# A change to a kernel

A Trainium2 kernel in raw Bass for eight cores. Each change is traced through the code before it is run; then its result is given, and at the end why.

## The inputs

From the reference program:

~~~python
kernel_name = 'mk_seq_postln_d1_jaxref_r8_e93d8a'
~~~

The reference program's inputs, by name, type and shape, before any split over the cores:

~~~text
L0_attn_x: float32 [2, 2048, 128]
L0_attn_W_in: float32 [128, 512]
L0_attn_conv_w: float32 [256, 1, 4]
L0_attn_conv_b: float32 [256]
L0_attn_W_x: float32 [256, 33]
L0_attn_A_log: float32 [256, 16]
L0_attn_D_param: float32 [256]
L0_attn_dt_bias: float32 [256]
L0_attn_W_out: float32 [256, 128]
L0_ffn_w_gate: float32 [352, 128]
L0_ffn_w_up: float32 [352, 128]
L0_ffn_w_down: float32 [128, 352]
~~~

## The kernel

This version passes the check below. Parts that the changes do not touch are left out, as marked.

~~~python
from contextlib import ExitStack
import concourse.bass as bass
from concourse import mybir
F32 = mybir.dt.float32
BF16 = mybir.dt.bfloat16
ALU = mybir.AluOpType
ACT = mybir.ActivationFunctionType
AX_X = mybir.AxisListType.X
P = 128
DM = 128
NH = 2
DI = NH * P
NS = 16
NTAP = 4
HALO = NTAP - 1
FI = 352
FJ = -(-FI // P)
FP = FJ * P
QB = 16
WCOLS = 2 * FP + FI
EPS = 1e-5
LOGIT_MAX = 40.0
MAGIC = float(2 ** 22)
LEAST = 1.5 * MAGIC
SHRINK = 1.0 - 2.0 ** -22
N_CORES = 8
T = 512
N_PRE_T = 3 * T
LEN = (T, 2 * T, T)
N_PRE = len(LEN) - 1
SEG = N_PRE
OFF = tuple(sum(LEN[:c]) for c in range(N_PRE + 1))
PIECES = tuple(n // T for n in LEN)
ALL_T = sum(LEN)
TT = T // P
GROUPS = tuple((t, t + 1) for t in range(TT))
Q_FIRST = tuple(lo * FI // QB for lo, _ in GROUPS)
VEC_STATES = ((0, 3, 8, 12), (1, 3, 8, 11, 14))
AT_TAPS = 0
AT_SEG_TAPS = 0
AT_Z = 4
AT_R = (4, 6)
AT_BC = (6, 7)
AT_LESS = (9, 9)
AT_LESS2 = (9, 11)
AT_SILU = (8, 7)
AT_DT = (11, 10)
AT_HIGH = (11, 9)
AT_MID = (12, 12)
AT_THIRD = (15, 13)
AT_CLAMP = (6, 7)
AT_SOFTPLUS = (7, 9)
AT_LAG = 10
AT_U = (11, 11)
AT_ZERO = 8
AT_TURN = 14
AT_KEEP = 1
FFN_ORDER = (0, 1, 2, 0, 0, 3, 1, 1, 2, 2, 0, 0, 3, 0, 0, 3, 1, 1, 0, 1, 0, 1, 0, 2, 3, 2, 1, 2,
             1, 2, 1, 3, 3, 2, 3, 2, 2, 0, 3, 0, 3, 0, 3, 0, 1, 0, 1, 1, 1, 2, 1, 2, 0, 2, 3, 0,
             3, 0, 3, 2, 1, 2, 1, 3, 1, 3, 2, 2, 3, 2, 3, 3, 0, 1, 0, 1, 2, 2, 3, 3, 3)
N_WEIGHT = 8
N_WIDE = N_WEIGHT // 2
N_BROW = 2
N_CROW = 3
N_PROD = 3
N_H = 3
V_PROD = ((NS - 2, 1), (NS - 1, 0), (NS - 1, 1))
N_SPLIT = 3
ROWS = N_SPLIT * 2 * NS
LOOK = 2
LAG = 2
C_LATE = 1
WARM_UP = 9
WARM_HEAD = 20
WARM_X = (16, 0, 0, 0)
WARM_H = (4, 2, 2, 0)
QSTEPS = 8
Q_ABS = 5
PACK = {}
for _name, _width in (("conv_b", NH), ("dt_bias", NH), ("D", NH), ("valid", N_PRE_T // T), ("A_log", NH * NS),
                      ("W_x", NH * (2 * NS + 1)), ("eye", P), ("pick", 2 * NS)):
    PACK[_name] = (sum(w for _, w in PACK.values()), _width)
PACK_COLS = sum(w for _, w in PACK.values())
def is_vec(c, s):
    return s in VEC_STATES[c]
def drives(c, s, half=NH - 1):
    done = sum(t < s + (half == NH - 1) for t in VEC_STATES[c]) * PIECES[c]
    return sum(len(VEC_STATES[b]) * PIECES[b] for b in range(c)) + done + (half < NH - 1)
def weighed(c, s, half=NH - 1):
    done = sum(t not in VEC_STATES[c] for t in range(s + (half == NH - 1))) * PIECES[c]
    return sum((NS - len(VEC_STATES[b])) * PIECES[b] for b in range(c)) + done + (half < NH - 1)
def sums(c, s, half=NH - 1):
    return NH * (c * NS + s) + half + 1
def last_vec(c, s):
    return max(((b, t) for b in range(N_PRE) for t in VEC_STATES[b] if (b, t) < (c, s)), default=None)
def mamba_ffn_program(nc, x_pre, x_seg, x_rows, pack, taps, w_in_d, w_out_d, w_ffn, out):
    ctx = ExitStack()
    with ctx:
        def sb(name, shape, dt=F32):
            return ctx.enter_context(nc.sbuf_tensor(name, shape, dt))
        def bank(name):
            return ctx.enter_context(nc.psum_tensor(name, [P, T], F32))
        def sem(name):
            return ctx.enter_context(nc.semaphore(name))
        packed = sb("packed", [P, PACK_COLS])
        def param(name, *shape):
            at, width = PACK[name]
            t = packed[:, at:at + width]
            return t.rearrange("p (h n) -> p h n", h=NH) if shape else t
        conv_bias, dt_b, d_skip, valid, ident, pick = (param(n) for n in ("conv_b", "dt_bias", "D", "valid", "eye", "pick"))
        a_log, w_x = param("A_log", NH), param("W_x", NH)
# ... lines 112 to 115 left out
        a_neg = sb("a_neg", [P, NH, NS])
# ... lines 117 to 126 left out
        xc = sb("xc", [P, NH, ALL_T])
        silu_z = sb("silu_z", [P, NH, T])
        pick_row = sb("pick_row", [ROWS, 2 * NS], BF16)
        neg_eye = sb("neg_eye", [(N_SPLIT - 1) * 2 * NS, 2 * NS], BF16)
        bc_rest = sb("bc_rest", [4 * NS, T])
        bc_parts = sb("bc_parts", [ROWS, ALL_T], BF16)
        dt = sb("dt", [P, NH, ALL_T])
        u = sb("u", [P, NH, ALL_T])
        lag = sb("lag", [P, NH, 1 + N_PRE_T])
        weight = sb("weight", [P, N_WEIGHT, NH * T])
        acc = sb("acc", [P, N_PRE, NH, NS])
        h0 = sb("h0", [P, NH, NS])
        y_gated = sb("y_gated", [P, NH, T])
        x_res = sb("x_res", [P, TT, DM])
        stats = sb("stats", [P, 2, TT, 6])
        mean_var = sb("mean_var", [P, 2, TT, 2])
        rstd = sb("rstd", [P, 2, TT])
        shift = sb("shift", [P, 2, TT])
        x1 = sb("x1", [P, TT, DM])
        x1_q = sb("x1_q", [P, TT, DM])
        x1_qt = sb("x1_qt", [P, T])
        gate = sb("gate", [P, TT, FI])
        hid = sb("hid", [P, TT, FI])
        w_raw = gate[:, :, :].rearrange("p t f -> p (t f)")[:, 0:WCOLS]
        w_quant = hid[:, :, :].rearrange("p t f -> p (t f)")[:, 0:3 * FP]
# ... lines 152 to 157 left out
        q_m = sb("q_m", [P, TT * FI])
        def tokens(c, piece=None):
            if piece is None:
                return slice(OFF[c], OFF[c] + LEN[c])
            return slice(OFF[c] + piece * T, OFF[c] + (piece + 1) * T)
        def h_at(s, halves):
            return lag[:, halves, s % N_H * T:(s % N_H + 1) * T]
        def prod_at(s, halves):
            return dt[:, halves, s % N_PROD * T:(s % N_PROD + 1) * T]
        def c_row_at(s):
            return xc[:, 0, s % N_CROW * T:(s % N_CROW + 1) * T]
        def weight_at(c, s, half):
            if PIECES[c] == 2:
                return weight[:, s % N_WIDE * 2 + half]
            return weight[:, s % N_WEIGHT, half * T:(half + 1) * T]
        kd_banks = ctx.enter_context(nc.psum_tensor("kd_banks", [P, 4, T], F32))
        row_banks = ctx.enter_context(nc.psum_tensor("row_banks", [P, 4, T], F32))
        def wide(banks, first):
            return banks[:, first:first + 2].rearrange("p b t -> p (b t)")
        d_banks = kd_banks[:, 2:4]
        d_bank = [kd_banks[:, 2 + half] for half in range(NH)]
# ... lines 179 to 186 left out
        def piece_of(bank, piece):
            return bank[:, piece * T:(piece + 1) * T]
        def row_bank(c, s):
            return wide(row_banks, (s + 1) % N_BROW * 2) if PIECES[c] == 2 else b_bank[s % N_BROW]
        seg_b_bank, seg_c_bank = b_bank[2:4], b_bank[0:2]
        y_bank = k_bank
        tile_first, tile_second = (*d_bank, *seg_c_bank), (*seg_b_bank, *k_bank)
        first_banks, second_banks = ([banks[lo:hi] for lo, hi in GROUPS] for banks in (tile_first, tile_second))
        def tile_at(banks, g, first=0):
            n = GROUPS[g][1] - GROUPS[g][0]
            return banks[:, first * n * P:(first + 1) * n * P]
# ... lines 198 to 236 left out
        dt_ready = sem("dt_ready")
        lag_ready = sem("lag_ready")
        u_ready = sem("u_ready")
        b_rep = sem("b_rep")
        drive_done = sem("drive_done")
        w_ready = sem("w_ready")
        z_weighted = sem("z_weighted")
        acc_done = sem("acc_done")
        h0_step = sem("h0_step")
        sb_rep = sem("sb_rep")
        sc_rep = sem("sc_rep")
        sdrive_ready = sem("sdrive_ready")
        c_ready = sem("c_ready")
        h_ready = sem("h_ready")
        prod_ready = sem("prod_ready")
        v_prod_ready = sem("v_prod_ready")
        summed = sem("summed")
        y_ready = sem("y_ready")
        out_done = [sem(f"out_done{p}") for p in range(len(GROUPS))]
        bn = [[sem(f"bn{i}_{p}") for p in range(len(GROUPS))] for i in range(2)]
        mv = [[sem(f"mv{i}_{p}") for p in range(len(GROUPS))] for i in range(2)]
        var = [[sem(f"var{i}_{p}") for p in range(len(GROUPS))] for i in range(2)]
        shift_ready = [[sem(f"shift_ready{i}_{p}") for p in range(len(GROUPS))] for i in range(2)]
        rstd_ready = [[sem(f"rstd_ready{i}_{p}") for p in range(len(GROUPS))] for i in range(2)]
        normed = [[sem(f"normed{i}_{p}") for p in range(len(GROUPS))] for i in range(2)]
        qx = [sem(f"qx{p}") for p in range(len(GROUPS))]
        qx_turned = [sem(f"qx_turned{p}") for p in range(len(GROUPS))]
        qxt = [sem(f"qxt{p}") for p in range(len(GROUPS))]
        gate_done = [sem(f"gate_done{t}") for t in range(TT)]
        gate_ready = [sem(f"gate_ready{t}") for t in range(TT)]
# ... lines 267 to 276 left out
        def _(sp):
            first = T + HALO
            for half in range(NH):
                at = slice(half * P, (half + 1) * P)
                sp.dma_start(w_in[:, at], w_in_d[:, at]).then_inc(conv_loaded[half], 16)
                sp.dma_start(taps_bc[:, at, :], taps[:, at, :].broadcast_to([P, P, NTAP])).then_inc(conv_loaded[half], 16)
                if half == 0:
                    sp.dma_start(pre_t[:, 0:first], x_pre[:, 0:first]).then_inc(first_loaded, 16)
                    sp.dma_start(packed[:, :], pack).then_inc(loaded, 16)
            sp.dma_start(w_raw[:, :], w_ffn).then_inc(ffn_loaded, 16)
            sp.dma_start(w_out[:, :, :], w_out_d).then_inc(ffn_loaded, 16)
            sp.dma_start(pre_t[:, first:], x_pre[:, first:]).then_inc(x_loaded, 16)
            sp.dma_start(seg_t[:, :], x_seg).then_inc(x_loaded, 16)
            sp.dma_start(w_in[:, DI:], w_in_d[:, DI:]).then_inc(x_loaded, 16)
            sp.dma_start(x_res[:, :, :], x_rows.rearrange("(t p) d -> p t d", p=P)).then_inc(res_loaded, 16)
            for (lo, hi), last_norm in zip(GROUPS, normed[1]):
                sp.wait_ge(last_norm, hi - lo)
                sp.dma_start(out[lo * P:hi * P, :].rearrange("(t p) d -> p t d", p=P),
                             out_rows[:, lo:hi]).then_inc(stored, 16)
            sp.wait_ge(stored, 16 * len(GROUPS))
        @block.tensor
        def _(pe):
# ... lines 299 to 321 left out
            def z(half):
                pe.wait_ge(acc_done, sums(*last_vec(1, AT_Z + 1)))
                mm(d_bank[half], w_in[:, DI + half * P:DI + (half + 1) * P], seg_t[:, HALO:HALO + T],
                   start=True, stop=True).then_inc(z_done, 1)
            def r(c, piece):
                if c == 0:
                    pe.wait_ge(loaded, 16)
                pe.wait_ge(xc_ready, (c + 1) * NH)
                for half in range(NH):
                    last = mm(piece_of(r_bank[c], piece), w_x[:, half, 2 * NS:2 * NS + 1].broadcast_to([P, P]),
                              xc[:, half, tokens(c, piece)], start=half == 0, stop=half == NH - 1)
                last.then_inc(r_done, 1)
            def bc(c, piece):
                if c == 0:
                    pe.wait_ge(w_valid_ready, 1)
                for half in range(NH):
                    by = w_x[:, half, 0:2 * NS] if c == SEG else w_valid[:, OFF[c] // T + piece, half]
                    last = mm(piece_of(bc_bank[c], piece)[0:2 * NS], by, xc[:, half, tokens(c, piece)],
                              start=half == 0, stop=half == NH - 1)
                last.then_inc(bc_done, 1)
            def less(c, part):
                if c == 1 and part == 1:
                    pe.wait_ge(neg_ready, 1)
                pe.wait_ge(bc_part, (c - 1) * (N_SPLIT - 1) + part + 1)
                taken = slice((part - 1) * 2 * NS, part * 2 * NS)
                for piece in range(PIECES[c]):
                    last = mm(piece_of(bc_bank[c], piece)[0:2 * NS], neg_eye[taken, :], bc_parts[taken, tokens(c, piece)],
                              start=False, stop=True, skip_group_check=True)
                last.then_inc(rest_done, 1)
            def row_read(c, s):
                if is_vec(c, s):
                    pe.wait_ge(drive_done, drives(c, s))
                else:
                    pe.wait_ge(acc_done, sums(c, s))
            def stay_warm(bank, products):
                last = None
                for _ in range(products):
                    last = mm(bank, zeros[:, 0:P], zeros[:, 0:bank.shape[-1]], start=True, stop=True)
                return last
            def zero_r():
                pe.wait_ge(dt_ready, 2 * NH)
                for piece in range(PIECES[1]):
                    last = stay_warm(piece_of(zero_bank[1], piece), 1)
                last.then_inc(d_zeroed, 1)
            def row(c, s):
                if s == 0:
                    pe.wait_ge(bc_ready, c + 1)
# ... lines 369 to 381 left out
            def turn_weights(n):
                pe.wait_ge(wq, QSTEPS)
                if n == 0:
                    pe.wait_ge(dt_ready, (SEG + 1) * NH)
                if n == 1:
                    pe.wait_ge(bc_ready, SEG + 1)
                if n == 2:
                    pe.wait_ge(w_kept, 1)
                for j in range(FJ):
                    last = turn(k_bank[n % 2][:, j * P:(j + 1) * P],
                                w_quant[:, (n * FJ + j) * P:(n * FJ + j + 1) * P], ident)
                last.then_inc(w_turned, 1)
# ... lines 394 to 420 left out
            for s in range(NS):
                if s + N_BROW < NS:
                    row(1, s + N_BROW)
                if s == AT_SEG_TAPS: conv(SEG, 0, 0, range(0, 2))
                if s == AT_SEG_TAPS + 1: conv(SEG, 0, 0, range(2, 4))
                if s == AT_SEG_TAPS + 2: conv(SEG, 1, 0, range(0, 2))
                if s == AT_SEG_TAPS + 3: conv(SEG, 1, 0, range(2, 4))
                if s == AT_Z:
                    z(0)
                    z(1)
                if s == AT_R[1]: r(SEG, 0)
                if s == AT_BC[1]: bc(SEG, 0)
                if s == AT_LESS[1]: less(SEG, 1)
                if s == AT_LESS2[1]: less(SEG, 2)
                if s == AT_TURN:
                    for part in range(3):
                        turn_weights(part)
            def seg_rows(s):
                for banks, first, at, read, reads, done in ((seg_b_bank, 0, s, sdrive_ready, NH, sb_rep),
                                                            (seg_c_bank, 2, NS + s, c_ready, 1, sc_rep)):
                    if s < 2:
                        row_read(N_PRE - 1, NS - N_BROW + first // 2)
                    else:
                        pe.wait_ge(read, (s - 1) * reads)
                    mm(banks[s % 2][:, :], pick_row[:, at:at + 1].broadcast_to([ROWS, P]), bc_parts[:, tokens(SEG)],
                       start=True, stop=True).then_inc(done, 1)
            def skip():
                pe.wait_ge(w_kept, 3)
                pe.wait_ge(skip_ready, 1)
                for half in range(NH):
                    mm(y_bank[half][:, :], skip_diag[:, half], xc[:, half, tokens(SEG)], start=True, stop=False)
            def add(s, half):
                if (s, half) in V_PROD:
                    pe.wait_ge(v_prod_ready, V_PROD.index((s, half)) + 1)
                else:
                    pe.wait_ge(prod_ready, s + 1)
                mm(y_bank[half][:, :], ident, prod_at(s, half), start=False,
                   stop=s == NS - 1).then_inc(summed, 1)
            def out_proj(g):
                pe.wait_ge(y_ready, g + 1)
                pe.wait_ge(h_ready, NH * NS)
                pe.wait_ge(c_ready, NS)
                mm(out_at[g], ident, x_res[:, g], start=True, stop=False)
                for half in range(NH):
                    last = mm(out_at[g], y_gated[:, half, g * P:(g + 1) * P], w_out[:, half], start=False,
                              stop=half == NH - 1)
                last.then_inc(out_done[g], 1)
            def turn_qx(g):
                lo, hi = GROUPS[g]
                pe.wait_ge(qx[g], QSTEPS)
                for t in range(lo, hi):
                    last = turn(turn_x_at[g][:, (t - lo) * P:(t - lo + 1) * P], x1_q[:, t], ident)
                last.then_inc(qx_turned[g], 1)
            def gate_proj(g):
                lo, hi = GROUPS[g]
                pe.wait_ge(qxt[g], 1)
                for t in range(lo, hi):
                    mm(gate_at[g][t - lo], x1_qt[:, t * P:(t + 1) * P], gate_t[:, 0:FI],
                       start=True, stop=True).then_inc(gate_done[t], 1)
            def up_proj(g):
                lo, hi = GROUPS[g]
                pe.wait_ge(sdrive_ready, NH * NS)
                pe.wait_ge(y_ready, len(GROUPS))
                for t in range(lo, hi):
                    mm(up_at[g][t - lo], x1_qt[:, t * P:(t + 1) * P], up_t[:, 0:FI],
                       start=True, stop=True).then_inc(up_done[t], 1)
            def add_x1(g):
                pe.wait_ge(hid_ready[g], 1)
                mm(down_at[g], ident, x1[:, g], start=True, stop=False)
            def turn_qh(g):
                pe.wait_ge(qh[g], QSTEPS)
                for j in range(FJ):
                    last = turn(turn_h_at[g][:, j * P:(j + 1) * P], hid_q[:, g, j * P:(j + 1) * P], ident)
                last.then_inc(qh_turned[g], 1)
            def down(g):
                pe.wait_ge(qht[g], 1)
                for j in range(FJ):
                    last = mm(down_at[g], hid_qt[:, j, g * P:(g + 1) * P], down_t[:, j], start=False, stop=j == FJ - 1)
                last.then_inc(down_done[g], 1)
            pe.wait_ge(bc_ready, SEG + 1)
            for s in range(LOOK):
                seg_rows(s)
# ... lines 503 to 514 left out
            for g in range(len(GROUPS)):
                out_proj(g)
            pe.wait_ge(y_ready, len(GROUPS))
            stay_warm(second_banks[-1][-1][:, :], WARM_X[0])
            turn_qx(0)
# ... lines 520 to 542 left out
        def _(act):
            fn = nc.scalar.activation
            def exp_tables():
                nc.scalar.preload_act_table_set("natural_log_exp_and_others")
            exp_tables()
            act.wait_ge(loaded, 16)
            fn(a_neg[:, :, :], a_log, ACT.Exp).then_inc(a_done, 1)
            act.wait_ge(a_done, 1)
            nc.scalar.mul(a_neg[:, :, :], a_neg[:, :, :], -1.0).then_inc(a_done, 1)
            def silu_x(c, half):
                act.wait_ge(conv_done[half], c + 1)
                fn(xc[:, half, tokens(c)], conv_bank[c][half], ACT.Silu, bias=conv_bias[:, half:half + 1]).then_inc(xc_ready, 1)
            def silu_of_z(half):
                act.wait_ge(z_done, half + 1)
                fn(silu_z[:, half], d_bank[half], ACT.Silu).then_inc(z_ready, 1)
            def take_bc(c, part):
                if part == 0:
                    act.wait_ge(bc_done, sum(PIECES[0:c + 1]))
                else:
                    act.wait_ge(rest_done, (c - 1) * (N_SPLIT - 1) + part)
                nc.scalar.copy(bc_parts[part * 2 * NS:(part + 1) * 2 * NS, tokens(c)],
                               bc_bank[c][0:2 * NS]).then_inc(bc_part if part < N_SPLIT - 1 else bc_ready, 1)
            def log_exp(c):
                e = [dt[:, half, tokens(c)] for half in range(NH)]
                for half in range(NH):
                    act.wait_ge(v_ready, c * NH + half + 1)
                    fn(e[half], e[half], ACT.Exp).then_inc(sp_exp, 1)
                for half in range(NH):
                    act.wait_ge(sp_exp, c * NH + half + 1)
                    fn(e[half], e[half], ACT.Ln, bias=1.0).then_inc(sp_ln, 1)
            def weights(c, s):
                if c == 0 and s >= N_WEIGHT:
                    act.wait_ge(acc_done, sums(0, s - N_WEIGHT))
                if c == 1 and s < N_WIDE:
                    act.wait_ge(acc_done, sums(0, NS - N_WEIGHT + 2 * s + 1))
                if c == 1 and s >= N_WIDE:
                    act.wait_ge(acc_done, sums(1, s - N_WIDE))
                for half in range(NH):
                    if s == 0:
                        act.wait_ge(lag_ready, c * NH + half + 1)
                    fn(weight_at(c, s, half), lag[:, half, tokens(c)], ACT.Exp,
                       scale=a_neg[:, half, s:s + 1]).then_inc(w_ready, 1)
            def keep_weights(n):
                act.wait_ge(w_turned, n + 1)
                to = (gate_t[:, :], up_t[:, :], down_t[:, :, :].rearrange("p j d -> p (j d)"))[n]
                nc.scalar.copy(to, k_bank[n % 2][:, 0:FP]).then_inc(w_kept, 1)
            silu_x(0, 0)
            act.wait_ge(wq, Q_ABS - 1)
            fn(q_m[:, 0:WCOLS], q_n[:, 0:WCOLS], ACT.Abs, scale=MAGIC).then_inc(wq, 1)
            silu_x(0, 1)
            nc.scalar.copy(pick_row[:, :], pick[0:ROWS, :]).then_inc(pick_ready, 1)
            exp_tables()
            log_exp(0)
            act.wait_ge(bc_high, 1)
            nc.scalar.copy(bc_parts[2 * NS:4 * NS, tokens(0)], bc_rest[2 * NS:4 * NS, 0:LEN[0]]).then_inc(bc_mid, 1)
            act.wait_ge(a_done, 2)
            for c in range(N_PRE):
                for s in range(NS):
# ... lines 601 to 610 left out
                        log_exp(n)
                    if s == AT_HIGH[c]: take_bc(n, 0)
                    if s == AT_MID[c]: take_bc(n, 1)
                    if s == AT_THIRD[c]: take_bc(n, 2)
            def seg_step(s):
                if s == 0:
                    act.wait_ge(dt_ready, (SEG + 1) * NH)
                if s < N_WEIGHT:
                    act.wait_ge(acc_done, sums(N_PRE - 1, NS - N_WIDE + s // 2))
                else:
                    act.wait_ge(h_ready, NH * (s - N_WEIGHT + 1))
                for half in range(NH):
                    fn(weight_at(SEG, s, half), dt[:, half, tokens(SEG)], ACT.Exp,
                       scale=a_neg[:, half, s:s + 1]).then_inc(w_ready, 1)
            def take_c(s):
                act.wait_ge(sc_rep, s + 1)
                if s >= N_CROW:
                    act.wait_ge(prod_ready, s - N_CROW + 1)
                nc.scalar.copy(c_row_at(s), seg_c_bank[s % 2][:, :]).then_inc(c_ready, 1)
            def norm_apply(g, which):
                act.wait_ge(rstd_ready[which][g], 1)
                act.wait_ge(shift_ready[which][g], 1)
                rows, to = ((out_at, x1), (down_at, out_rows))[which]
                fn(to[:, g], rows[g], ACT.Identity, bias=shift[:, which, g:g + 1],
                   scale=rstd[:, which, g:g + 1]).then_inc(normed[which][g], 1)
            def magnitude(q, n, to):
                act.wait_ge(q, Q_ABS - 1)
                fn(to, n, ACT.Abs, scale=MAGIC).then_inc(q, 1)
            def abs_x(g):
                at = slice(Q_FIRST[g] * QB, Q_FIRST[g] * QB + DM)
                magnitude(qx[g], q_n[:, at], q_m[:, at])
            def abs_h(g):
                at = slice(Q_FIRST[g] * QB, Q_FIRST[g] * QB + FI)
                magnitude(qh[g], q_n[:, at], q_m[:, at])
            def keep_qx(g):
                act.wait_ge(qx_turned[g], 1)
                nc.scalar.copy(x1_qt[:, g * P:(g + 1) * P], turn_x_at[g]).then_inc(qxt[g], 1)
            def silu_gate(g):
                act.wait_ge(gate_done[g], 1)
                fn(gate[:, g], gate_at[g][0], ACT.Silu).then_inc(gate_ready[g], 1)
            def keep_qh(g):
                act.wait_ge(qh_turned[g], 1)
                nc.scalar.copy(hid_qt[:, :, g * P:(g + 1) * P],
                               turn_h_at[g].rearrange("p (j t) -> p j t", t=P)).then_inc(qht[g], 1)
            for s in range(NS):
                seg_step(s)
                if s == AT_KEEP:
                    for part in range(3):
                        keep_weights(part)
                if s >= C_LATE:
                    take_c(s - C_LATE)
            nc.scalar.preload_act_table_set("silu_and_others")
            for s in range(NS - C_LATE, NS):
                take_c(s)
            norm_apply(0, 0)
            norm_apply(1, 0)
            abs_x(0)
            norm_apply(2, 0)
            norm_apply(3, 0)
            abs_x(1)
            keep_qx(0)
            abs_x(2)
            silu_gate(0)
            keep_qx(1)
            abs_x(3)
            silu_gate(1)
# ... lines 677 to 690 left out
            norm_apply(2, 1)
        def quantise(engine, ops, step, q, src, tiles, width, dst, first=0):
            blocks = tiles * width // QB
            n_, m_ = (t[:, first * QB:(first + blocks) * QB] for t in (q_n, q_m))
            scale, inv = (t[:, first:first + blocks] for t in (q_scale, q_inv))
            def spread(t):
                return t.unsqueeze(2).broadcast_to([P, blocks, QB])
            def by_block(t):
                return t.rearrange("p (b k) -> p b k", k=QB)
            if step > 1:
                engine.wait_ge(q, step - 1)
            if step == 1:
                ops.tensor_reduce(scale, by_block(src), AX_X, ALU.max, apply_absolute_value=True).then_inc(q, 1)
            if step == 2:
                ops.tensor_scalar(scale, scale, 1.0 / 6.0, 1e-12, ALU.mult, ALU.max).then_inc(q, 1)
            if step == 3:
                ops.reciprocal(inv, scale).then_inc(q, 1)
            if step == 4:
                ops.scalar_tensor_tensor(by_block(n_), by_block(src), SHRINK, spread(inv), ALU.mult,
                                         ALU.mult).then_inc(q, 1)
            if step == 6:
                ops.scalar_tensor_tensor(n_, m_, LEAST, n_, ALU.max, ALU.subtract).then_inc(q, 1)
            if step == 7:
                ops.scalar_tensor_tensor(n_, m_, LEAST, n_, ALU.max, ALU.subtract).then_inc(q, 1)
            if step == 8:
                ops.tensor_tensor(dst, n_.rearrange("p (t b k) -> p t b k", t=tiles, k=QB),
                                spread(scale).rearrange("p (t b) k -> p t b k", t=tiles), ALU.mult).then_inc(q, 1)
        def quantise_hid(engine, ops, g, step):
            lo, hi = GROUPS[g]
            if step == 1:
                for t in range(lo, hi):
                    engine.wait_ge(hid_ready[t], 1)
            quantise(engine, ops, step, qh[g], hid[:, lo:hi].rearrange("p t f -> p (t f)"), hi - lo, FI,
                     hid_q[:, lo:hi, 0:FI].rearrange("p t (b k) -> p t b k", k=QB), Q_FIRST[g])
        @block.vector
        def _(vec):
            V = nc.vector
            def quantise_weights(step):
                if step == 1:
                    vec.wait_ge(ffn_loaded, 16 * n_ffn_loads)
                quantise(vec, V, step, wq, w_raw, 1, WCOLS, w_quant[:, 0:WCOLS].rearrange("p (t b k) -> p t b k", t=1, k=QB))
            def quantise_x1(g, step):
                lo, hi = GROUPS[g]
                if step == 1:
                    vec.wait_ge(normed[0][g], hi - lo)
                quantise(vec, V, step, qx[g], x1[:, lo:hi].rearrange("p t d -> p (t d)"), hi - lo, DM,
                         x1_q[:, lo:hi].rearrange("p t (b k) -> p t b k", k=QB), Q_FIRST[g])
            def clamp(c):
                vec.wait_ge(r_done, sum(PIECES[0:c + 1]))
                for half in range(NH):
                    V.tensor_scalar(dt[:, half, tokens(c)], r_bank[c], dt_b[:, half:half + 1], LOGIT_MAX,
                                    ALU.add, ALU.min).then_inc(v_ready, 1)
            def softplus(c):
                for half in range(NH):
                    vec.wait_ge(sp_ln, c * NH + half + 1)
                    V.scalar_tensor_tensor(dt[:, half, tokens(c)], r_bank[c], dt_b[:, half:half + 1],
                                           dt[:, half, tokens(c)], ALU.add, ALU.max).then_inc(dt_ready, 1)
            def run_lag(c):
                if c == 0:
                    vec.wait_ge(lag0_ready, 1)
                vec.wait_ge(d_zeroed, c + 1)
                for half in range(NH):
                    vec.wait_ge(dt_ready, c * NH + half + 1)
                    if c > 0:
                        vec.wait_ge(lag_ready, (c - 1) * NH + half + 1)
                    V.tensor_tensor_scan(lag[:, half, 1 + OFF[c]:1 + OFF[c] + LEN[c]], zero_bank[c],
                                         dt[:, half, tokens(c)], lag[:, half, OFF[c]:OFF[c] + 1],
                                         ALU.max, ALU.add).then_inc(lag_ready, 1)
            def drive_step(c, s, half):
                if half == 0:
                    vec.wait_ge(b_rep, c * NS + s + 1)
                    vec.wait_ge(u_ready, c + 1)
                    if (c, s) == (0, VEC_STATES[0][0]):
                        vec.wait_ge(lag_ready, NH)
# ... lines 765 to 770 left out
                if PIECES[c] == 1:
                    row = row_bank(c, s).unsqueeze(1).broadcast_to([P, NH, T])
                    V.tensor_tensor(drive_banks[c], u[:, :, tokens(c)], row, ALU.mult).then_inc(drive_done, 1)
                else:
                    if half == 1:
                        vec.wait_ge(acc_done, sums(c, s, 0))
                    V.tensor_tensor(drive_wide, u[:, half, tokens(c)], row_bank(c, s),
                                    ALU.mult).then_inc(drive_done, 1)
            def sum_half(c, s, half):
                if is_vec(c, s):
                    vec.wait_ge(w_ready, sums(c, s, half))
                    vec.wait_ge(drive_done, drives(c, s, half if PIECES[c] == 2 else NH - 1))
                    by = drive_wide if PIECES[c] == 2 else drive_banks[c][:, half]
                else:
                    vec.wait_ge(b_rep, c * NS + s + 1)
                    vec.wait_ge(z_weighted, weighed(c, s, half if PIECES[c] == 2 else NH - 1))
                    by = row_bank(c, s)
                w = weight_at(c, s, half)
                V.scalar_tensor_tensor(w, w, 1.0, by, ALU.mult, ALU.mult,
                                       accum_out=acc[:, c, half, s:s + 1]).then_inc(acc_done, 1)
            def first_state():
                vec.wait_ge(acc_done, NH * NS * N_PRE)
                V.tensor_tensor(h0[:, :, :], acc[:, 0], acc[:, 1], ALU.add).then_inc(h0_step, 1)
            def seg_drive_step(s, half):
                if s == 0 and half == 0:
                    vec.wait_ge(u_ready, SEG + 1)
                    vec.wait_ge(acc_done, sums(*last_vec(SEG, 0)))
                vec.wait_ge(sb_rep, s + 1)
                if s > 0:
                    vec.wait_ge(h_ready, NH * (s - 1) + half + 1)
                V.tensor_tensor(d_bank[half], u[:, half, tokens(SEG)], seg_b_bank[s % 2],
                                ALU.mult).then_inc(sdrive_ready, 1)
            def scan_step(s, half):
                if s == 0 and half == 0:
                    vec.wait_ge(h0_step, 1)
                if half == 0 and s >= N_H:
                    vec.wait_ge(prod_ready, s - N_H + 1)
                vec.wait_ge(w_ready, sums(SEG, s, half))
                vec.wait_ge(sdrive_ready, NH * s + half + 1)
                V.tensor_tensor_scan(h_at(s, half), weight_at(SEG, s, half), d_bank[half],
                                     h0[:, half, s:s + 1], ALU.mult, ALU.add).then_inc(h_ready, 1)
            def weigh_h(s, half):
                vec.wait_ge(c_ready, s + 1)
                vec.wait_ge(h_ready, NH * s + half + 1)
                vec.wait_ge(summed, NH * (s - N_PROD + 1))
                V.tensor_tensor(prod_at(s, half), h_at(s, half), c_row_at(s), ALU.mult).then_inc(v_prod_ready, 1)
            def gate_y(g):
                vec.wait_ge(summed, NH * NS)
                vec.wait_ge(z_ready, NH)
                at = slice(GROUPS[g][0] * P, GROUPS[g][1] * P)
                for half in range(NH):
                    last = V.tensor_tensor(y_gated[:, half, at], y_bank[half][:, at], silu_z[:, half, at], ALU.mult)
                last.then_inc(y_ready, 1)
            def norm_stats(g, which):
                vec.wait_ge((out_done, down_done)[which][g], 1)
                V.bn_stats(stats[:, which, g], (out_at, down_at)[which][g]).then_inc(bn[which][g], 1)
            def norm_aggregate(g, which):
                vec.wait_ge(bn[which][g], 1)
                for t in range(*GROUPS[g]):
                    last = V.bn_aggr(mean_var[:, which, t], stats[:, which, t])
                last.then_inc(mv[which][g], 1)
            def norm_apply_last(g):
                vec.wait_ge(rstd_ready[1][g], 1)
                V.tensor_scalar(out_rows[:, g], down_at[g], mean_var[:, 1, g, 0:1], rstd[:, 1, g:g + 1],
                                ALU.subtract, ALU.mult).then_inc(normed[1][g], 1)
            def hidden(g, t):
                vec.wait_ge(up_done[t], 1)
                vec.wait_ge(gate_ready[t], 1)
                V.tensor_tensor(hid[:, t], gate[:, t], up_at[g][t - GROUPS[g][0]], ALU.mult).then_inc(hid_ready[t], 1)
            def ffn_step(g, step):
                if step == 0: gate_y(g)
                if step == 1: norm_stats(g, 0)
                if step == 2: norm_aggregate(g, 0)
                if 3 <= step < 7: quantise_x1(g, step - 2)
                if 7 <= step < 10: quantise_x1(g, step - 1)
                if step == 10: hidden(g, g)
                if 11 <= step < 15: quantise_hid(vec, V, g, step - 10)
                if 15 <= step < 18: quantise_hid(vec, V, g, step - 9)
                if step == 18: norm_stats(g, 1)
                if step == 19: norm_aggregate(g, 1)
                if step == 20: norm_apply_last(g)
# ... lines 852 to 861 left out
            last.then_inc(skip_ready, 1)
            V.tensor_scalar(neg_eye[:, :], pick[0:(N_SPLIT - 1) * 2 * NS, :], -1.0, None, ALU.mult).then_inc(neg_ready, 1)
            for n in range(N_PRE_T // T):
                last = V.tensor_scalar(w_valid[:, n], w_x[:, :, 0:2 * NS], valid[:, n:n + 1], None, ALU.mult)
# ... lines 866 to 890 left out
            for s in range(NS):
                sum_half(1, s, 0)
                if is_vec(1, s):
                    drive_step(1, s, 1)
                elif s + 1 < NS and is_vec(1, s + 1):
                    drive_step(1, s + 1, 0)
                sum_half(1, s, 1)
                if s == AT_CLAMP[1]: clamp(SEG)
                if s == AT_SOFTPLUS[1]: softplus(SEG)
            for half in range(NH):
                seg_drive_step(0, half)
            first_state()
            for s in range(NS):
                for half in range(NH):
                    scan_step(s, half)
                if s + 1 < NS:
                    for half in range(NH):
                        seg_drive_step(s + 1, half)
            for s, half in V_PROD:
                weigh_h(s, half)
            reached = [0] * len(GROUPS)
            for g in FFN_ORDER:
                ffn_step(g, reached[g])
                reached[g] += 1
        @block.gpsimd
        def _(pool):
            G = nc.gpsimd
            G.memset(zeros[:, :], 0.0).then_inc(zeros_ready, 1)
# ... lines 919 to 922 left out
            def dt_times_x(c):
                pool.wait_ge(dt_ready, (c + 1) * NH)
                pool.wait_ge(xc_ready, (c + 1) * NH)
                to, step, x = (t[:, :, tokens(c)] for t in (u, dt, xc))
                G.tensor_tensor(to, step, x, ALU.mult).then_inc(u_ready, 1)
            def weigh_u(c, s):
                pool.wait_ge(u_ready, c + 1)
                if PIECES[c] == 1:
                    pool.wait_ge(w_ready, sums(c, s))
                    w = weight[:, s % N_WEIGHT].rearrange("p (h t) -> p h t", h=NH)
                    G.tensor_tensor(w, w, u[:, :, tokens(c)], ALU.mult).then_inc(z_weighted, 1)
                    return
                for half in range(NH):
                    pool.wait_ge(w_ready, sums(c, s, half))
                    w = weight_at(c, s, half)
                    G.tensor_tensor(w, w, u[:, half, tokens(c)], ALU.mult).then_inc(z_weighted, 1)
            def weigh_h(s):
                pool.wait_ge(c_ready, s + 1)
                pool.wait_ge(h_ready, NH * (s + 1))
                if s >= N_PROD:
                    pool.wait_ge(summed, NH * (s - N_PROD + 1))
                halves = [half for half in range(NH) if (s, half) not in V_PROD]
                if halves:
                    at = slice(halves[0], halves[-1] + 1)
                    row = c_row_at(s).unsqueeze(1).broadcast_to([P, len(halves), T])
                    G.tensor_tensor(prod_at(s, at), h_at(s, at), row, ALU.mult).then_inc(prod_ready, 1)
            def inverse_deviation(g, which):
                lo, hi = GROUPS[g]
                pool.wait_ge(mv[which][g], 1)
                to = rstd[:, which, lo:hi]
                G.tensor_tensor(to, mean_var[:, which, lo:hi, 1], eps[:, lo:hi], ALU.add).then_inc(var[which][g], 1)
                pool.wait_ge(var[which][g], 1)
                G.tensor_tensor(to, to, minus_half[:, lo:hi], ALU.pow).then_inc(rstd_ready[which][g], 1)
                if (g, which) != (len(GROUPS) - 1, 1):
                    pool.wait_ge(rstd_ready[which][g], 1)
                    G.tensor_scalar(shift[:, which, lo:hi], mean_var[:, which, lo:hi, 0], rstd[:, which, lo:hi], -1.0,
                                    ALU.mult, ALU.mult).then_inc(shift_ready[which][g], 1)
            pool.wait_ge(fills, 4)
            dt_times_x(0)
            for c in range(N_PRE):
                for s in range(NS):
                    if not is_vec(c, s):
                        weigh_u(c, s)
                    if s == AT_U[c]: dt_times_x(c + 1)
            for s in range(NS):
                weigh_h(s)
            for g in range(len(GROUPS)):
                inverse_deviation(g, 0)
            for g in range(len(GROUPS)):
                inverse_deviation(g, 1)
def kernel(**inputs):
    import numpy as np
    from concourse import bacc
    from concourse.bass_utils import run_bass_kernel_spmd
    arrays = {n.removeprefix("L0_"): np.asarray(a) for n, a in inputs.items()}
    x = arrays["attn_x"]
    n_seq, seq_len, _ = x.shape
    quarters = seq_len // T
    assert seq_len == N_PRE_T + T and n_seq * quarters == N_CORES
    def by_channel(a):
        return a.reshape(NH, P, -1).transpose(1, 0, 2).reshape(P, -1)
# ... lines 984 to 996 left out
    pick[0:N_SPLIT * 2 * NS] = np.tile(np.eye(2 * NS, dtype=np.float32), (N_SPLIT, 1))
# ... lines 998 to 1015 left out
    args = [nc.dram_tensor("in_" + n, in_maps[0][n].shape, F32, kind="ExternalInput").ap() for n in order]
    out = nc.dram_tensor("out", (T, DM), F32, kind="ExternalOutput").ap()
# ... lines 1018 to 1022 left out
~~~

## The check

Each version is built for the chip and then run in the instruction-level simulator with its race detector on. The run must end, and the outputs must be finite and agree with the reference within bounds. A version can fail by a data race, a semaphore race, a deadlock, NaN or inf, wrong values, a read of memory that it has not written, or a refusal by the build. The simulator fills memory that was never written with NaN and refuses most reads of bytes that still belong to an earlier tile.

## Change 1, to the kernel above

~~~diff
--- before.py
+++ after.py
@@ -54,7 +54,6 @@
 AT_U = (11, 11)
 AT_ZERO = 8
 AT_TURN = 14
-AT_KEEP = 1
 FFN_ORDER = (0, 1, 2, 0, 0, 3, 1, 1, 2, 2, 0, 0, 3, 0, 0, 3, 1, 1, 0, 1, 0, 1, 0, 2, 3, 2, 1, 2,
              1, 2, 1, 3, 3, 2, 3, 2, 2, 0, 3, 0, 3, 0, 3, 0, 1, 0, 1, 1, 1, 2, 1, 2, 0, 2, 3, 0,
              3, 0, 3, 2, 1, 2, 1, 3, 1, 3, 2, 2, 3, 2, 3, 3, 0, 1, 0, 1, 2, 2, 3, 3, 3)
@@ -64,12 +63,14 @@
 N_CROW = 3
 N_PROD = 3
 N_H = 3
-V_PROD = ((NS - 2, 1), (NS - 1, 0), (NS - 1, 1))
+V_PROD = ((NS - 1, 1),)
+POOL_DRIVES = (2, 5, 8, 11, 13)
+DRIVE_EARLY = 2
+B_EARLY = 2
 N_SPLIT = 3
 ROWS = N_SPLIT * 2 * NS
 LOOK = 2
 LAG = 2
-C_LATE = 1
 WARM_UP = 9
 WARM_HEAD = 20
 WARM_X = (16, 0, 0, 0)
@@ -91,6 +92,10 @@
     return sum((NS - len(VEC_STATES[b])) * PIECES[b] for b in range(c)) + done + (half < NH - 1)
 def sums(c, s, half=NH - 1):
     return NH * (c * NS + s) + half + 1
+def seg_drives(s, half=NH - 1):
+    return NH * sum(t not in POOL_DRIVES for t in range(s)) + (half + 1) * (s not in POOL_DRIVES)
+def pool_drives(s):
+    return sum(t <= s for t in POOL_DRIVES)
 def last_vec(c, s):
     return max(((b, t) for b in range(N_PRE) for t in VEC_STATES[b] if (b, t) < (c, s)), default=None)
 def mamba_ffn_program(nc, x_pre, x_seg, x_rows, pack, taps, w_in_d, w_out_d, w_ffn, out):
@@ -136,6 +141,8 @@
         weight = sb("weight", [P, N_WEIGHT, NH * T])
         acc = sb("acc", [P, N_PRE, NH, NS])
         h0 = sb("h0", [P, NH, NS])
+        b_row = sb("b_row", [P, 2, T])
+        pool_drive = sb("pool_drive", [P, 2, NH, T])
         y_gated = sb("y_gated", [P, NH, T])
         x_res = sb("x_res", [P, TT, DM])
         stats = sb("stats", [P, 2, TT, 6])
@@ -246,6 +253,8 @@
         sb_rep = sem("sb_rep")
         sc_rep = sem("sc_rep")
         sdrive_ready = sem("sdrive_ready")
+        b_row_ready = sem("b_row_ready")
+        pdrive_ready = sem("pdrive_ready")
         c_ready = sem("c_ready")
         h_ready = sem("h_ready")
         prod_ready = sem("prod_ready")
@@ -436,13 +445,16 @@
                     for part in range(3):
                         turn_weights(part)
             def seg_rows(s):
-                for banks, first, at, read, reads, done in ((seg_b_bank, 0, s, sdrive_ready, NH, sb_rep),
-                                                            (seg_c_bank, 2, NS + s, c_ready, 1, sc_rep)):
+                for banks, first, at, done in ((seg_b_bank, 0, s, sb_rep), (seg_c_bank, 2, NS + s, sc_rep)):
                     if s < 2:
                         row_read(N_PRE - 1, NS - N_BROW + first // 2)
+                    elif first == 2:
+                        pe.wait_ge(c_ready, s - 1)
+                    elif s - 2 in POOL_DRIVES:
+                        pe.wait_ge(b_row_ready, pool_drives(s - 2))
                     else:
-                        pe.wait_ge(read, (s - 1) * reads)
-                    mm(banks[s % 2][:, :], pick_row[:, at:at + 1].broadcast_to([ROWS, P]), bc_parts[:, tokens(SEG)],
+                        pe.wait_ge(sdrive_ready, seg_drives(s - 2))
+                    mm(banks[s % 2], pick_row[:, at:at + 1].broadcast_to([ROWS, P]), bc_parts[:, tokens(SEG)],
                        start=True, stop=True).then_inc(done, 1)
             def skip():
                 pe.wait_ge(w_kept, 3)
@@ -453,7 +465,7 @@
                 if (s, half) in V_PROD:
                     pe.wait_ge(v_prod_ready, V_PROD.index((s, half)) + 1)
                 else:
-                    pe.wait_ge(prod_ready, s + 1)
+                    pe.wait_ge(prod_ready, NH * s + half + 1)
                 mm(y_bank[half][:, :], ident, prod_at(s, half), start=False,
                    stop=s == NS - 1).then_inc(summed, 1)
             def out_proj(g):
@@ -479,7 +491,8 @@
                        start=True, stop=True).then_inc(gate_done[t], 1)
             def up_proj(g):
                 lo, hi = GROUPS[g]
-                pe.wait_ge(sdrive_ready, NH * NS)
+                pe.wait_ge(sdrive_ready, seg_drives(NS - 1))
+                pe.wait_ge(b_row_ready, len(POOL_DRIVES))
                 pe.wait_ge(y_ready, len(GROUPS))
                 for t in range(lo, hi):
                     mm(up_at[g][t - lo], x1_qt[:, t * P:(t + 1) * P], up_t[:, 0:FI],
@@ -620,12 +633,21 @@
                 else:
                     act.wait_ge(h_ready, NH * (s - N_WEIGHT + 1))
                 for half in range(NH):
-                    fn(weight_at(SEG, s, half), dt[:, half, tokens(SEG)], ACT.Exp,
-                       scale=a_neg[:, half, s:s + 1]).then_inc(w_ready, 1)
+                    to = weight_at(SEG, s, half)
+                    if s in POOL_DRIVES:
+                        act.wait_ge(h_ready, NH * (s - 1) + half + 1)
+                        to = d_bank[half]
+                    fn(to, dt[:, half, tokens(SEG)], ACT.Exp, scale=a_neg[:, half, s:s + 1]).then_inc(w_ready, 1)
+            def take_b(s):
+                act.wait_ge(sb_rep, s + 1)
+                n = pool_drives(s) - 1
+                if n >= 2:
+                    act.wait_ge(pdrive_ready, n - 1)
+                nc.scalar.copy(b_row[:, n % 2], seg_b_bank[s % 2]).then_inc(b_row_ready, 1)
             def take_c(s):
                 act.wait_ge(sc_rep, s + 1)
                 if s >= N_CROW:
-                    act.wait_ge(prod_ready, s - N_CROW + 1)
+                    act.wait_ge(prod_ready, NH * (s - N_CROW + 1))
                 nc.scalar.copy(c_row_at(s), seg_c_bank[s % 2][:, :]).then_inc(c_ready, 1)
             def norm_apply(g, which):
                 act.wait_ge(rstd_ready[which][g], 1)
@@ -652,16 +674,19 @@
                 act.wait_ge(qh_turned[g], 1)
                 nc.scalar.copy(hid_qt[:, :, g * P:(g + 1) * P],
                                turn_h_at[g].rearrange("p (j t) -> p j t", t=P)).then_inc(qht[g], 1)
+            seg_step(0)
+            seg_step(1)
+            for part in range(3):
+                keep_weights(part)
             for s in range(NS):
-                seg_step(s)
-                if s == AT_KEEP:
-                    for part in range(3):
-                        keep_weights(part)
-                if s >= C_LATE:
-                    take_c(s - C_LATE)
+                if s == 0:
+                    take_c(0)
+                if s >= 2:
+                    take_c(s - 1)
+                    seg_step(s)
+                if s + B_EARLY in POOL_DRIVES: take_b(s + B_EARLY)
             nc.scalar.preload_act_table_set("silu_and_others")
-            for s in range(NS - C_LATE, NS):
-                take_c(s)
+            take_c(NS - 1)
             norm_apply(0, 0)
             norm_apply(1, 0)
             abs_x(0)
@@ -803,11 +828,16 @@
             def scan_step(s, half):
                 if s == 0 and half == 0:
                     vec.wait_ge(h0_step, 1)
-                if half == 0 and s >= N_H:
-                    vec.wait_ge(prod_ready, s - N_H + 1)
+                if s >= N_H:
+                    vec.wait_ge(prod_ready, NH * (s - N_H) + half + 1)
                 vec.wait_ge(w_ready, sums(SEG, s, half))
-                vec.wait_ge(sdrive_ready, NH * s + half + 1)
-                V.tensor_tensor_scan(h_at(s, half), weight_at(SEG, s, half), d_bank[half],
+                if s in POOL_DRIVES:
+                    vec.wait_ge(pdrive_ready, pool_drives(s))
+                    w, drive = d_bank[half], pool_drive[:, pool_drives(s) % 2, half]
+                else:
+                    vec.wait_ge(sdrive_ready, seg_drives(s, half))
+                    w, drive = weight_at(SEG, s, half), d_bank[half]
+                V.tensor_tensor_scan(h_at(s, half), w, drive,
                                      h0[:, half, s:s + 1], ALU.mult, ALU.add).then_inc(h_ready, 1)
             def weigh_h(s, half):
                 vec.wait_ge(c_ready, s + 1)
@@ -903,7 +933,7 @@
             for s in range(NS):
                 for half in range(NH):
                     scan_step(s, half)
-                if s + 1 < NS:
+                if s + 1 < NS and s + 1 not in POOL_DRIVES:
                     for half in range(NH):
                         seg_drive_step(s + 1, half)
             for s, half in V_PROD:
@@ -936,16 +966,20 @@
                     pool.wait_ge(w_ready, sums(c, s, half))
                     w = weight_at(c, s, half)
                     G.tensor_tensor(w, w, u[:, half, tokens(c)], ALU.mult).then_inc(z_weighted, 1)
-            def weigh_h(s):
+            def weigh_h(s, half):
                 pool.wait_ge(c_ready, s + 1)
-                pool.wait_ge(h_ready, NH * (s + 1))
+                pool.wait_ge(h_ready, NH * s + half + 1)
                 if s >= N_PROD:
-                    pool.wait_ge(summed, NH * (s - N_PROD + 1))
-                halves = [half for half in range(NH) if (s, half) not in V_PROD]
-                if halves:
-                    at = slice(halves[0], halves[-1] + 1)
-                    row = c_row_at(s).unsqueeze(1).broadcast_to([P, len(halves), T])
-                    G.tensor_tensor(prod_at(s, at), h_at(s, at), row, ALU.mult).then_inc(prod_ready, 1)
+                    pool.wait_ge(summed, NH * (s - N_PROD) + half + 1)
+                G.tensor_tensor(prod_at(s, half), h_at(s, half), c_row_at(s), ALU.mult).then_inc(prod_ready, 1)
+            def drive_own(s):
+                n = pool_drives(s)
+                pool.wait_ge(u_ready, SEG + 1)
+                pool.wait_ge(b_row_ready, n)
+                if n > 2:
+                    pool.wait_ge(h_ready, NH * (POOL_DRIVES[n - 3] + 1))
+                row = b_row[:, (n - 1) % 2].unsqueeze(1).broadcast_to([P, NH, T])
+                G.tensor_tensor(pool_drive[:, n % 2], u[:, :, tokens(SEG)], row, ALU.mult).then_inc(pdrive_ready, 1)
             def inverse_deviation(g, which):
                 lo, hi = GROUPS[g]
                 pool.wait_ge(mv[which][g], 1)
@@ -965,7 +999,11 @@
                         weigh_u(c, s)
                     if s == AT_U[c]: dt_times_x(c + 1)
             for s in range(NS):
-                weigh_h(s)
+                if s + DRIVE_EARLY in POOL_DRIVES:
+                    drive_own(s + DRIVE_EARLY)
+                for half in range(NH):
+                    if (s, half) not in V_PROD:
+                        weigh_h(s, half)
             for g in range(len(GROUPS)):
                 inverse_deviation(g, 0)
             for g in range(len(GROUPS)):
~~~

### Trace

1. Hunks in order.
- Constants: `AT_KEEP` and `C_LATE` go. `V_PROD` shrinks to `((15, 1),)`. `POOL_DRIVES=(2,5,8,11,13)`, `DRIVE_EARLY=2` and `B_EARLY=2` arrive.
- Helpers `seg_drives` and `pool_drives`.
- SBUF `b_row [P,2,T]` and `pool_drive [P,2,NH,T]`; semaphores `b_row_ready` and `pdrive_ready`.
- PE: waits of `seg_rows`, `add` and `up_proj`.
- ACT: `seg_step` writes `d_bank` for Pool steps; new `take_b`; `take_c` counts halves; new loop order.
- DVE: `scan_step` operands and waits; `seg_drive_step` skipped for Pool steps.
- Pool: `weigh_h` per half; new `drive_own`; loop.

2. Counts. `seg_drives(0)=2`, `seg_drives(3)=4+2=6`, `seg_drives(6)=8+2=10`. DVE drives steps 0,1,3,4,6,7,9,10,12,14,15, eleven steps with 22 increments. `seg_drives(14)=20`, `seg_drives(15)=22`. `up_proj` passes NS-1=15, so it waits for 22, the full total, and for `b_row_ready` 5, the total of `take_b`. Both are reachable and cover every read of `seg_b_bank`.

3. B rows in PSUM. `seg_rows(s)` overwrites `seg_b_bank[s % 2]`, last used by s-2. At s=3 it waits `sdrive_ready >= seg_drives(1)=4`. At s=4 step 2 is Pool's, so it waits `b_row_ready >= 1`, the copy in `take_b(2)`. At s=13 it waits `b_row_ready >= 4`, at s=15 for 5. Each is the one reader of that row. `take_b` waits `sb_rep >= s+1` before reading. PE may meanwhile write the other parity, another bank. C rows: `c_ready >= s-1` equals the old `(s - 1) * 1`.

4. `b_row` slots. `take_b` uses n=0..4, slot n%2. For n=2 (s=8) it waits `pdrive_ready >= 1`, which Pool raises after reading slot 0 for s=2; for n=4, `>= 3`, after the read for s=8. `drive_own` takes n=1..5 and reads `(n - 1) % 2`, the same slots, after `b_row_ready >= n`. The first read is therefore of written bytes.

5. `pool_drive` slots. Writer: `n % 2` with n=1,2,3,4,5 giving 1,0,1,0,1. Reader: `pool_drives(s) % 2`, the same numbers. For n=3 the wait is `h_ready >= NH * (POOL_DRIVES[0] + 1)=6`, both scans of state 2; n=4 gives 12, state 5; n=5 gives 18, state 8. The scan waits `pdrive_ready >= n`. Reuse is ordered.

6. Does ACT's exp into `d_bank[half]` meet DVE there? `seg_step(2)` waits `h_ready >= 3` for half 0 and 4 for half 1, the scans of state 1 that read those banks. While ACT writes half 0, DVE may scan half 1, a different bank; the Trainium skill's PSUM page makes collisions a matter of bank and quadrant. The scan of state 2 waits `w_ready >= sums(SEG,2,half)`. Then `seg_drive_step(3, half)` waits `h_ready >= 2*2+half+1`, the scan that read the exp. States 11 and 13 have 12 between them, a DVE drive: `seg_step(13)` waits `h_ready >= 25` and 26, scans of 12. No two Pool steps are adjacent, so each wait names the last reader.

7. Operand legality. The Pool-step scan takes `d_bank[half]` in PSUM and `pool_drive` in SBUF: one PSUM tensor input, with the roles of decay and drive kept by `w, drive` and `ALU.mult, ALU.add`. `h0` is a pointer scalar in SBUF. `drive_own` has all operands in SBUF, shapes [P,2,T]; Pool touches no PSUM. ACT's outputs are F32, a 4-byte write. `banks[s % 2]` without `[:, :]` is already how `seg_drive_step` reads it.

8. Weight slots. Steps 2,5,8,11,13 leave their slots unused. Step 10 writes slot 2 after `h_ready >= 6`, still later than any use. `w_ready` rises twice per state in order, so `sums(SEG, s, half)` holds.

9. Per-half products. Pool raises `prod_ready` for (0,0),(0,1)...(15,0), 31 in total. `add(s, half)` waits `2s+half+1`; (15,0) gives 31. (15,1) waits `v_prod_ready >= 1`. Product slot: `weigh_h(3,0)` waits `summed >= 1`, `weigh_h(14,1)` waits `24`, which is add(11,1). DVE's (15,1) waits `summed >= 26`, add(12,1). H slot: `scan_step(3,0)` waits `prod_ready >= 1`, `scan_step(15,1)` waits 26, which is (12,1). C slot: `take_c(3)` waits 2, `take_c(15)` waits 26, both halves of state 12. All name the right reader.

10. First use of `prod_at(0,0)` in `dt` columns now waits `h_ready >= 1` rather than 2. Does half 1's scan protect anything of half 0? It reads only half 1's `lag`, `weight` and bank. State 0's first scan itself follows `h0_step`, which follows all `acc_done`. The weaker wait loses nothing.

11. Deadlock, early trips. ACT order: steps 0 and 1, keeps, `take_c(0)`, `take_b(2)`, `take_c(1)`, step 2, `take_c(2)`, step 3, `take_b(5)`. `take_b(2)` needs row 2, which needs DVE drive 0. DVE then scans 0, drives 1, scans 1, which frees step 2; Pool's `drive_own(2)` precedes `weigh_h(0)` and needs only `b_row_ready` 1. `take_b(5)` needs B row 5, which needs drive 3 after scan 2; everything for that was issued earlier. Row 4's C part needs `c_ready` 3, reached at `take_c(2)`. Row 5's B product is issued before its own C wait of 4, so `take_c(3)` behind `take_b(5)` does not block it.

12. Middle and last trips. `take_b(8)` at s=6 follows `take_c(5)`, so row 7's C wait of 6 is met; drive 6 needs scan 5, with `drive_own(5)` issued at Pool's s=3. `take_b(11)` at s=9 needs `c_ready` 9 for row 10 (met) and drive 9 after scan 8. `take_b(13)` at s=11 needs row 13: `b_row_ready` 4 met, row 12's C wait of 11 met by `take_c(10)`, drive 10 met. Pool's `drive_own(13)` before `weigh_h(11)` waits on that copy alone besides `h_ready` 18. The PE loop around `seg_rows` and `add` is left out; with `LOOK`=2, even adds of the loop's own state s ahead of row s+2 need products up to state 3 for row 5 and up to 11 for row 13.

13. That extreme should be tested: add(11) before row 13 would need `weigh_h(11)`, behind `drive_own(13)`, a cycle. `LAG = 2` names adds of s-2, hence at most add(9) before row 13; `weigh_h(9)` needs `c_ready` 10 and `drive_own(11)`, both earlier. Printed constants thus give no cycle, though the call lines are not visible.

14. Space: 4096+8192=12288 bytes per partition added. Printed buffers come to roughly 136 KB, far below 208 KiB; the total with left-out ones cannot be formed.

15. Tail. `out_proj` still waits `h_ready` 32 and `c_ready` 16, which cover `d_bank` (ACT's writes there precede scans) and `seg_c_bank`. `keep_weights` stays before `take_c(0)`, as before.

16. Forecast: a pass. The riskiest access is ACT's exp into `d_bank[half]`, closed by `act.wait_ge(h_ready, NH * (s - 1) + half + 1)` and by the scan's `w_ready` wait. The remaining doubt is the unprinted PE order.

Verdict before the run: it passes the check (chance of passing: 86 in 100).

### Result

The version passed the check.

## Why change 1 passed

A near version deadlocked:

~~~text
DeadlockException: Deadlock detected!
simulate(): machine quiescent with 44 timeline(s) still parked — deadlock:
  core 0 I-1219: parked on SemWait { wait: SyncWait { sync_type: semaphore, id: 140, ant_name: Some("w_ready"), wait_mode: sem_ge_imm, wait_value: Some(71), wait_reg: None }, receive_overhead_ns: 11 }
  core 0 I-1671: parked on SemWait { wait: SyncWait { sync_type: semaphore, id: 149, ant_name: Some("c_ready"), wait_mode: sem_ge_imm, wait_value: Some(3), wait_reg: None }, receive_overhead_ns: 8 }
[cut]
~~~

From that version to this one:

~~~diff
--- before.py
+++ after.py
@@ -680,10 +680,10 @@
                 keep_weights(part)
             for s in range(NS):
-                if s + B_EARLY in POOL_DRIVES: take_b(s + B_EARLY)
+                if s == 0:
+                    take_c(0)
                 if s >= 2:
                     take_c(s - 1)
                     seg_step(s)
-                if s == 0:
-                    take_c(0)
+                if s + B_EARLY in POOL_DRIVES: take_b(s + B_EARLY)
             nc.scalar.preload_act_table_set("silu_and_others")
             take_c(NS - 1)
~~~

The easiest place to break is the ACT queue, which serves both `sb_rep` copies and `c_ready` copies. `take_b(5)` waits for `sb_rep >= 6`, the B product of row 5. On PE that product comes after `seg_rows(4)`, whose C part waits `pe.wait_ge(c_ready, s - 1)`, that is 3, and the third C copy is `take_c(2)`. In this version the trip s=3 runs `take_c(2)` and `seg_step(3)`, and only then `if s + B_EARLY in POOL_DRIVES: take_b(s + B_EARLY)`, so the count of 3 comes first.

The near version put that line at the head of the trip. There `take_b(5)` stood ahead of `take_c(2)`: ACT waited for row 5, while PE waited for `c_ready` 3. The message prints a wait for that value, but Pool's `weigh_h(2, 0)` waits for `c_ready` 3 as well, and the printed line, numbered above the `w_ready` one, is likely Pool's, whose block is written last; the PE wait in `seg_rows(4)` comes from the code. It also prints `w_ready` 71, which is `sums(SEG, 3, 0)` = 2·35+1, likely `scan_step(3, 0)` waiting for the exp of `seg_step(3)`, also behind `take_b(5)`. The message does not name the ACT wait; the code gives it.

The deciding rule comes from the code: a wait on an engine's queue holds its later instructions, so a copy must not be queued ahead of one that its own producer needs.

On a chip. No chip run of this version is shown, and a pass in the simulator leaves that open.

The trace in hindsight. The forecast was right. Step 11 decided it: it wrote the ACT order with `take_c(2)`, step 3, then `take_b(5)`, and found `c_ready` 3 met at `take_c(2)`. Step 12 gave the same for `take_b(8)`, `take_b(11)` and `take_b(13)`.

Step 10 is false in "It reads only half 1's `lag`": the scan writes `h_at`, which is `lag`, and reads `weight`, `d_bank` and `h0`. Step 11's "needs only `b_row_ready` 1" and step 12's "waits on that copy alone besides `h_ready` 18" omit `pool.wait_ge(u_ready, SEG + 1)`. None changes the outcome.

Step 13 inferred the add order from `LAG = 2`, with the calls left out. The pass shows that the unprinted PE order closes no cycle in the simulator.

To carry over. When a new copy is put on an engine that already frees another bank for the same producer, write out that engine's order for each trip that holds the copy and check that every count the producer needs before this copy's row is raised ahead of the copy's wait.
